# A change to a kernel

A Trainium2 kernel in raw Bass. Each change is traced through the code before it is run; then its result is given, and at the end why.

## The inputs

From the reference program:

~~~python
kernel_name = 'mk_prb_d2_jaxref_r8_2739e7'
~~~

The reference program's inputs, by name, type and shape:

~~~text
L0_attn_hidden_states: float32 [4, 512, 256]
L0_attn_w_qkv: float32 [768, 256]
L0_attn_b_qkv: float32 [768]
L0_attn_w_out: float32 [256, 256]
L0_attn_b_out: float32 [256]
L0_ffn_gate_weight: float32 [16, 256]
L0_ffn_w_gate: float32 [16, 256, 176]
L0_ffn_w_up: float32 [16, 256, 176]
L0_ffn_w_down: float32 [16, 176, 256]
L0_ffn_ws_gate: float32 [256, 352]
L0_ffn_ws_up: float32 [256, 352]
L0_ffn_ws_down: float32 [352, 256]
L1_attn_w_qkv: float32 [384, 256]
L1_attn_b_qkv: float32 [384]
L1_attn_w_out: float32 [256, 256]
L1_attn_b_out: float32 [256]
L1_ffn_W1: float32 [7, 256, 256]
L1_ffn_Wg: float32 [7, 256, 256]
L1_ffn_W2: float32 [7, 256, 256]
L1_ffn_Ws1: float32 [256, 256]
L1_ffn_Wsg: float32 [256, 256]
L1_ffn_Ws2: float32 [256, 256]
L1_ffn_gate_w: float32 [256, 7]
L1_ffn_gate_b: float32 [7]
L1_ffn_biases: float32 [7]
~~~

## The kernel

This version passes the check below. Parts that the changes do not touch are left out, as marked.

~~~python
import concourse.bass as bass
from concourse import mybir
from contextlib import ExitStack
P = 128
B, S, H = 4, 512, 256
T = B * S
TT = T // P
KH = H // P
QT = S // P
E0, TOP0, F0, FS0 = 16, 4, 176, 352
E1, TOP1, F1 = 7, 3, 256
NF0, G0 = 5, 5
NF1, G1 = 4, 4
WC = 2 * KH * P
WT = WC + H
WS = WT + P
NG, R, HD = 8, 4, 8
EPS = 1e-5
LN_COLS = 2 * (E0 + 1)
LN_COLS1 = 2 * (E1 + 1)
AW0 = KH * 3 * H + KH * H + KH * E0
AW1 = KH * (H + 2 * NG * HD) + KH * H + KH * (E1 + 1)
NSELQ = 2 * 4 * P
NSELK = 2 * NG * P
GATE_STEPS = 12
CF = P + 1 + E0 * E0 + E1 * E1 + R
BF = 6 + 3 + 2 * E1 + 2 * H
def program(nc, x_in, aw0_in, aw1_in, sel_in, ffn0_in, ffn1_in, const_in, bias_in, out):
# ... lines 29 to 31 left out
    with ctx:
# ... lines 33 to 40 left out
        wt = sb("wt", [P, T], f32r)
        raw = sb("raw", [P, NF0 * WS])
        awr = sb("awr", [P, max(2 * AW0, 2 * AW1 + NSELQ + NSELK)], f32r)
# ... lines 44 to 55 left out
        psum = ctx.enter_context(nc.psum_tensor("psum", [P, 8, 512], f32))
# ... lines 57 to 64 left out
        def carve(tensor):
            at = [0]
# ... lines 67 to 110 left out
        rec = tf(QT * R)
# ... lines 112 to 117 left out
        for nf in (NF0, NF1):
# ... lines 119 to 123 left out
        compared = [[work_f[:, a + i * n:a + (i + 1) * n] for i in range(2)]
# ... lines 125 to 127 left out
        s_raw, s_split, s_wh = sem("s_raw"), sem("s_split"), sem("s_wh")
        s_dve, s_xb, s_ve, s_rt = sem("s_dve"), sem("s_xb"), sem("s_ve"), sem("s_rt")
        s_xn, s_xnT, s_xh, s_xl = sem("s_xn"), sem("s_xnT"), sem("s_xh"), sem("s_xl")
        s_lg, s_ex, s_exd = sem("s_lg"), sem("s_ex"), sem("s_exd")
        s_gw, s_gt, s_wt = sem("s_gw"), sem("s_gt"), sem("s_wt")
        s_lc, s_g0, s_g1 = sem("s_lc"), sem("s_g0"), sem("s_g1")
        a_pj, a_hi, a_lo, a_vt, a_vx = sem("a_pj"), sem("a_hi"), sem("a_lo"), sem("a_vt"), sem("a_vx")
# ... lines 135 to 140 left out
        b_pj, b_kv, b_hi, b_lo, b_vt, b_va = (sem(n) for n in ("b_pj", "b_kv", "b_hi", "b_lo", "b_vt", "b_va"))
        b_sq, b_qs, b_sk, b_ks, b_sn, b_mx = (sem(n) for n in ("b_sq", "b_qs", "b_sk", "b_ks", "b_sn", "b_mx"))
        b_m1, b_m2, b_mt, b_qm, b_st, b_ex = (sem(n) for n in ("b_m1", "b_m2", "b_mt", "b_qm", "b_st", "b_ex"))
        b_km = sem("b_km")
        b_pv, b_ot, b_ox, b_rc, b_on, b_nt = (sem(n) for n in ("b_pv", "b_ot", "b_ox", "b_rc", "b_on", "b_nt"))
        b_nh, b_nl, b_o, b_y = (sem(n) for n in ("b_nh", "b_nl", "b_o", "b_y"))
        block = ctx.enter_context(nc.Block())
        SPLIT_A0 = 1
        SPLIT_F0 = SPLIT_A0
        SPLIT_A1 = SPLIT_F0 + G0 * NF0 + 1
# ... lines 151 to 158 stand in the diff
                sp.dma_start(x[:, b * QT:(b + 1) * QT, :],
                             x_in[b * S:(b + 1) * S, :].rearrange("(t p) h -> p t h", p=P)).then_inc(s_x[b], 16)
            sp.dma_start(const[:], const_in).then_inc(s_c, 16)
            sp.dma_start(bias[:], bias_in).then_inc(s_c, 16)
            sp.dma_start(raw[:, 0:AW0], aw0_in).then_inc(s_raw, 16)
            with sp.Fori(0, G0) as g:
                sp.wait_ge(s_split, g * NF0 + SPLIT_F0)
                sp.dma_start(raw[:], ffn0_in[bass.ts(g, P), :]).then_inc(s_raw, 16)
            sp.wait_ge(s_split, SPLIT_F0 + G0 * NF0)
            sp.dma_start(raw[:, 0:AW1], aw1_in).then_inc(s_raw, 16)
            sp.dma_start(raw[:, AW1:AW1 + NSELQ + NSELK], sel_in).then_inc(s_raw, 16)
            with sp.Fori(0, G1) as g:
                sp.wait_ge(s_split, g * NF1 + SPLIT_F1)
                sp.dma_start(raw[:, 0:NF1 * WS], ffn1_in[bass.ts(g, P), :]).then_inc(s_raw, 16)
            for b in range(B):
                sp.wait_ge(f_y[1], (G1 - 1) * B + b + 2)
# ... lines 175 to 178 left out
        def _(pool):
# ... lines 180 to 190 left out
            def add_bias(layer):
                pool.wait_ge(s_xn, (layer + 1) * TT)
                nc.gpsimd.tensor_tensor(x[:], x[:], bo[layer].unsqueeze(1).broadcast_to([P, TT, H]),
                                        ALU.add).then_inc(s_xb, 1)
            def split_tile(layer, f, wh):
                fw_hi, fw_lo = fw[layer]
                high(fw_hi[:, f, :], raw[:, f * WS:(f + 1) * WS]).then_inc(s_wh, 1)
                pool.wait_ge(s_wh, wh)
                nc.gpsimd.tensor_tensor(fw_lo[:, f, :], raw[:, f * WS:f * WS + WT],
                                        fw_hi[:, f, 0:WT].bitcast(f32), ALU.subtract).then_inc(s_split, 1)
# ... lines 201 to 208 left out
            for g in range(1, G0):
                pool.wait_ge(s_raw, g * 16 + 2 * 16)
                for f in range(NF0):
                    pool.wait_ge(f_dn[0], g * (B * NF0) + (f + 1 - NF0))
                    split_tile(0, f, g * NF0 + (1 + f + 1))
            pool.wait_ge(s_raw, (G0 + 3) * 16)
            high(awr[:, 0:AW1], raw[:, 0:AW1]).then_inc(s_wh, 1)
            pool.wait_ge(s_wh, 1 + G0 * NF0 + 1)
            high(awr[:, 2 * AW1:2 * AW1 + NSELQ + NSELK], raw[:, AW1:AW1 + NSELQ + NSELK])
            nc.gpsimd.tensor_tensor(awr[:, AW1:2 * AW1], raw[:, 0:AW1], awr[:, 0:AW1].bitcast(f32),
                                    ALU.subtract).then_inc(s_split, 1)
            for b in range(B):
                root(1, b)
            def key_copies(b, g):
                pool.wait_ge(b_ks, b * NG + (g + 1))
# ... lines 224 to 234 left out
            pool.wait_ge(s_raw, (G0 + 4) * 16)
# ... lines 236 to 241 left out
            for g in range(1, G1):
                pool.wait_ge(s_raw, g * 16 + (G0 + 4) * 16)
                for f in range(NF1):
                    pool.wait_ge(f_dn[1], g * (B * NF1) + (f + 1 - NF1))
                    split_tile(1, f, g * NF1 + (2 + G0 * NF0 + f + 1))
        @block.tensor
        def _(pe):
# ... lines 249 to 252 left out
            def tokens_t(layer, b):
                pe.wait_ge(s_xn, layer * TT + (b + 1) * QT)
                for k in range(KH):
                    for t in range(QT):
                        ins = nc.tensor.transpose(psum[:, xt_bank(layer, b, k), t * P:(t + 1) * P],
                                                  xn[:, b * QT + t, k * P:(k + 1) * P], ident)
                    ins.then_inc(s_xnT, 1)
            def logits(layer, b, o):
                gate_hi, gate_lo = (w0_hi[2], w0_lo[2]) if layer == 0 else (w1_hi[2], w1_lo[2])
                tok = slice(b * S, (b + 1) * S)
                for k in range(KH):
                    ins = mm3(o, gate_hi[k], gate_lo[k], xt_hi[:, k, tok], xt_lo[:, k, tok], k == 0, k == KH - 1)
                ins.then_inc(s_lg, 1)
# ... lines 266 to 272 left out
            def to_tokens(bank, y_hi, y_lo, w_hi, w_lo, first, last):
                for t in range(QT):
                    tok = slice(t * P, (t + 1) * P)
                    ins = mm3(psum[:, bank + t // 2, (t % 2) * H:(t % 2 + 1) * H], y_hi[:, tok], y_lo[:, tok],
                              w_hi, w_lo, first and t % 2 == 0, last and t % 2 == 1)
                return ins
# ... lines 279 to 288 stand in the diff
                rows = LN_COLS1 if layer else LN_COLS
                def up(j, g, g_off):
                    k, f = j // nf, j % nf
                    pe.wait_ge(s_split, g * nf + (split0 + f + 1 + g_off * nf))
                    if not (isinstance(g, int) and j < 2):
                        pe.wait_ge(h, g * nt + (j - 1 + g_off * nt))
                    tok = slice(k * S, (k + 1) * S)
                    for c in range(2):
                        for i in range(KH):
# ... lines 298 to 303 stand in the diff
                    k, f = j // nf, j % nf
                    pe.wait_ge(lo, g * nt + (j + 1))
                    if f == 0:
                        pe.wait_ge(yf, g * B + (k + 1))
                    to_tokens(6, h_hi[:, j % 4, :], h_lo[:, j % 4, :], fw_hi[:, f, WC:WT], fw_lo[:, f, WC:WT],
                              f == 0, f == nf - 1).then_inc(dn, 1)
                up(0, 0, 0)
                up(1, 0, 0)
                with pe.Fori(0, groups - 1) as g:
# ... lines 313 to 318 left out
                for j in range(nt):
                    if j + 2 < nt:
                        up(j + 2, groups - 1, 0)
# ... lines 322 to 333 left out
            def values_by_key0(b1):
# ... lines 335 to 340 left out
            def attention0(b, last):
                pe.wait_ge(a_lo, b * 4 + 4)
                for t in range(QT):
                    if t == 2:
                        pe.wait_ge(a_y, b + 1)
                    for i in range(KH):
                        q = slice(t * P, (t + 1) * P)
                        ins = mm3(psum[:, t, :], qk_hi[:, i, q], qk_lo[:, i, q], qk_hi[:, 2 + i, :],
                                  qk_lo[:, 2 + i, :], i == 0, i == KH - 1)
                    ins.then_inc(a_sc, 1)
# ... lines 351 to 359 stand in the diff
                if not last:
                    project0(4, 6, b + 1, 2)
# ... lines 362 to 367 left out
                if not last:
# ... lines 369 to 375 left out
            pe.wait_ge(s_split, SPLIT_A0)
            pe.wait_ge(s_xl, 4)
            project0(0, 4, 0, 0)
            tokens_t(0, B - 1)
            for b in range(B):
                if b % 2 == 0:
                    pe.wait_ge(s_xl, 6 + b)
                logits(0, b, psum[:, 4 + b, :])
# ... lines 384 to 388 left out
            pe.wait_ge(a_lo, 4)
            with pe.Fori(0, B - 1) as b:
# ... lines 391 to 399 stand in the diff
                    ins = mm3(o, w1_hi[0][:, i, n * P:(n + 1) * P], w1_lo[0][:, i, n * P:(n + 1) * P],
                              xt_hi[:, i, bass.ts(b1, S)], xt_lo[:, i, bass.ts(b1, S)], i == 0, i == KH - 1)
                ins.then_inc(b_pj, 1)
            def values_by_key(o):
                for t in range(QT):
                    ins = nc.tensor.transpose(o[:, t * P:(t + 1) * P], kv[:, t * P:(t + 1) * P], ident)
                ins.then_inc(b_vt, 1)
            def stack_q(g):
                nc.tensor.matmul(psum[:, 0, :], selq[:, 0, g % 4, :], qc_hi[:, g % NG // 4, :], start=True, stop=False)
                nc.tensor.matmul(psum[:, 0, :], selq[:, 1, g % 4, :], qc_lo[:, g % NG // 4, :],
                                 start=False, stop=True).then_inc(b_sq, 1)
            def stack_k(g):
                nc.tensor.matmul(psum[:, 0, :], selk[0:64, 0, g % NG, :], kc_hi[0:64, :], start=True, stop=False)
                nc.tensor.matmul(psum[:, 0, :], selk[0:64, 1, g % NG, :], kc_lo[0:64, :],
                                 start=False, stop=True).then_inc(b_sk, 1)
            def scores(b, g, i):
                if not (isinstance(b, int) and b * NG + g == 0 and i < 2):
# ... lines 417 to 428 left out
            def values(b, g, t):
# ... lines 430 to 432 left out
                if t == 0 and g == 0:
                    pe.wait_ge(b_va, b + 1)
# ... lines 435 to 449 left out
            TRANSPOSED = (0, 1, 3, 4, 8, 9, 12, 14)
            VALUED = (6, 10)
# ... lines 452 to 457 stand in the diff
                            pe.wait_ge(b_km, b * NG + (s + 1))
                    if front:
# ... lines 460 to 462 left out
                    if back:
                        if i in TRANSPOSED:
# ... lines 465 to 504 stand in the diff
                    maxima_t(b, s)
                if back:
                    values(b, s - 1, QT - 1)
            def sequence(b, last):
# ... lines 509 to 514 stand in the diff
                outputs_t(b, NG - 1)
# ... lines 516 to 551 stand in the diff
                        ins = nc.tensor.transpose(psum[:, 2 * b + k, t * P:(t + 1) * P],
                                                  on[:, b * QT + t, k * P:(k + 1) * P], ident)
                    ins.then_inc(b_nt, 1)
            for b in range(B):
                tok = slice(b * S, (b + 1) * S)
                pe.wait_ge(b_nl, 2 * b + 2)
                for i in range(KH):
# ... lines 559 to 566 stand in the diff
                return nc.scalar.copy(o, i)
            def high_parts(layer, b):
                for k in range(KH):
                    act.wait_ge(s_xnT, layer * 2 * B + b * KH + k + 1)
                    copy(xt_hi[:, k, b * S:(b + 1) * S], psum[:, xt_bank(layer, b, k), :]).then_inc(s_xh, 1)
# ... lines 572 to 576 left out
            def logits(layer, b, o):
                act.wait_ge(s_lg, layer * B + b + 1)
                copy(lt[layer][:, b, :], o).then_inc(s_lt, 1)
            def gating_exp(ne, count, n):
                act.wait_ge(s_ex, count)
                nc.scalar.activation(pr[:, 0:n, 0:ne], pr[:, 0:n, 0:ne], ACT.Exp).then_inc(s_exd, 1)
# ... lines 583 to 589 stand in the diff
                def group(g, norms):
                    for j in range(nt):
                        act.wait_ge(gu, g * nt + (j + 1))
                        nc.scalar.activation(sg[:, j % 2, :], psum[:, j % 2, :], ACT.Silu).then_inc(s, 1)
                        act.wait_ge(h, g * nt + (j + 1))
                        copy(h_hi[:, j % 4, :], hh[:, j % 2, :]).then_inc(hi, 1)
                        if norms and nf < j < nt - nf and j % nf == 3:
                            normalised(1, j // nf - 1)
                with act.Fori(0, groups - 1) as g:
                    group(g, False)
                group(groups - 1, layer == 0)
            for b in range(B):
# ... lines 602 to 608 stand in the diff
                for n in range(4):
                    act.wait_ge(a_pj, b1 * 6 + (n + 1))
                    nc.scalar.activation(qk_hi[:, n, :], psum[:, o0 + n, :], ACT.Identity, bias=bq0[:, n:n + 1]).then_inc(a_hi, 1)
            def values_projected(b1, o0):
                for n in (4, 5):
                    act.wait_ge(a_pj, b1 * 6 + (n + 1))
                    nc.scalar.activation(vt[:, n - 4, :], psum[:, o0 + n - 4, :], ACT.Identity, bias=bq0[:, n:n + 1]).then_inc(a_vt, 1)
            def values_by_key0(b1):
                for c in range(2):
                    act.wait_ge(a_vx, b1 * 2 + (c + 1))
                    copy(v_hi[:, 2 * c:2 * c + 2, :], psum[:, 6 + c, :].rearrange("p (t h) -> p t h", h=H)).then_inc(a_vh, 1)
            def attention0(b, last):
# ... lines 621 to 624 left out
                if not last:
                    projections(b + 1, 4)
                for t in range(QT):
                    act.wait_ge(a_pt, b * QT + (t + 1))
                    copy(p_hi[:, :, t * P:(t + 1) * P], psum[:, 4 + t, :].rearrange("p (c q) -> p c q", q=P)).then_inc(a_ph, 1)
                gating_exp(E0, b + 1, QT)
                if not last:
                    values_projected(b + 1, 2)
                for c in range(KH):
                    act.wait_ge(a_cx, b * 2 + (c + 1))
                    copy(c_hi[:, c, :], psum[:, c, :]).then_inc(a_ch, 1)
                if not last:
# ... lines 637 to 639 left out
            high_parts(0, B - 1)
            for b in range(B):
                logits(0, b, psum[:, 4 + b, :])
            values_projected(0, 4)
            values_by_key0(0)
            with act.Fori(0, B - 1) as b:
                attention0(b, False)
# ... lines 647 to 654 stand in the diff
                    nc.scalar.activation(kv[:], o, ACT.Identity, bias=bq1[:, 2:3]).then_inc(b_kv, 1)
                    nc.scalar.activation(kc_hi[:], o, ACT.Identity, bias=bq1[:, 2:3]).then_inc(b_hi, 1)
            def stack_q(b, g):
                act.wait_ge(b_sq, b * NG + (g + 1))
                copy(qs[g % 2], psum[:, 0, :]).then_inc(b_qs, 1)
            def stack_k(b, g):
                act.wait_ge(b_sk, b * NG + (g + 1))
                if g >= 1:
                    act.wait_ge(b_km, b * NG + g)
                nc.scalar.activation(ks, psum[:, 0, :], ACT.Identity, bias=kone).then_inc(b_ks, 1)
            def stage(b, s, last):
                back, stacks = s >= 1, not (last and s >= NG - 1)
                following = not last and s >= 1
                if last and s == NG:
                    gating_exp(E1, B + 1, TT)
                for t in range(QT):
                    if back:
                        g = s - 1
                        for h in range(2):
                            act.wait_ge(b_st, b * (2 * NG * QT) + ((g * QT + t) * 2 + h + 1))
                            if g * QT + t >= 2:
                                act.wait_ge(b_pv, b * (NG * QT) + (g * QT + t - 1))
                            nc.scalar.activation(pt[t % 2][:, 2 * h:2 * h + 2, :], psum[:, 3 + 2 * h:5 + 2 * h, :],
                                                 ACT.Exp, scale=float(HD) ** -0.5).then_inc(b_ex, 1)
                    if following and s == NG - 1:
                        if t == 0:
                            compact(2, b + 1, psum[:, 0, :])
                        if t == 1:
                            stack_q(b, s + 1)
                        if t == 2:
                            stack_k(b, s + 1)
                    elif stacks:
                        if t == 0:
                            stack_q(b, s + 1)
                        if t == 1:
                            stack_k(b, s + 1)
                        if t == 2 and following and s in (NG - 3, NG - 2):
                            compact(s - (NG - 3), b + 1, psum[:, 0, :])
                if back:
                    act.wait_ge(b_pv, b * (NG * QT) + s * QT)
                    if s >= 2:
                        act.wait_ge(b_ox, b * NG + (s - 1))
                    copy(ot[:], psum[:, 7, :]).then_inc(b_ot, 1)
# ... lines 698 to 715 stand in the diff
            for s in range(1, NG + 1):
                stage(B - 1, s, True)
            gating_weights(1)
            for n in range(2 * B):
                act.wait_ge(b_nt, n + 1)
                b, k = n // KH, n % KH
                copy(on_hi[:, k, b * S:(b + 1) * S], psum[:, n, :]).then_inc(b_nh, 1)
            feed_forward(1, NF1, G1)
        @block.vector
        def _(dve):
# ... lines 726 to 750 left out
            def low_parts(layer, b):
                for k in range(KH):
                    dve.wait_ge(s_xh, layer * 2 * B + b * KH + k + 1)
                    tok = slice(b * S, (b + 1) * S)
                    v.tensor_tensor(xt_lo[:, k, tok], psum[:, xt_bank(layer, b, k), :], xt_hi[:, k, tok].bitcast(f32),
                                    ALU.subtract).then_inc(s_xl, 1)
            def take_logits(layer, ne):
# ... lines 758 to 762 left out
                logits = psum[:, 4:8, :].rearrange("p b (t e) -> p (b t) e", e=P)[:, :, 0:ne]
                if layer == 0:
                    v.tensor_copy(lg[:, :, 0:ne], logits).then_inc(s_lc, 1)
                else:
                    v.tensor_tensor(lg[:, :, 0:ne], logits, gate_b.unsqueeze(1).broadcast_to([P, TT, ne]),
                                    ALU.add).then_inc(s_lc, 1)
                dve.wait_ge(s_lc, layer + 1)
            def gating(layer, ne, top, count, tiles, n, chain, base):
                step = [0]
                assert layer == 1 or n == QT
# ... lines 773 to 776 left out
                ne1 = ne + 1
                l, p, rk = lg[:, tiles, 0:ne], pr[:, 0:n, 0:ne], rank[:, 0:n, 0:ne]
                if layer == 0:
                    l = rank[:, QT:2 * QT, 0:ne]
                sm5, sm6, sm7 = (rs[:, i, 0:n] for i in (5, 6, 7))
                col = lambda c: c.unsqueeze(2).broadcast_to([P, n, ne])
                def exponents():
                    if layer == 0:
# ... lines 785 to 791 stand in the diff
                    then(v.tensor_tensor(p, p, col(sm7), ALU.mult))
                    ca, cb = (c[:, 0:n * ne * ne].rearrange("p (t a b) -> p t a b", a=ne, b=ne) for c in compared[layer])
                    if layer == 1:
                        then(v.tensor_tensor(l, p, route_b.unsqueeze(1).broadcast_to([P, n, ne]), ALU.add))
                    low = (low0, low1)[layer].rearrange("p (a b) -> p a b", b=ne).unsqueeze(1).broadcast_to([P, n, ne, ne])
                    other = l.unsqueeze(2).broadcast_to([P, n, ne, ne])
                    own = l.unsqueeze(3).broadcast_to([P, n, ne, ne])
                    v.tensor_tensor(ca, other, own, ALU.is_gt)
# ... lines 800 to 805 stand in the diff
                    if layer == 1:
                        then(v.reduce_sum(sm6, p, AX.X))
                        then(v.reciprocal(sm7, sm6))
                        then(v.tensor_tensor(p, p, col(sm7), ALU.mult))
                    g = gw[:, 0:TT * 2 * ne1].rearrange("p (t c) -> p t c", c=2 * ne1)[:, tiles, :]
# ... lines 811 to 817 stand in the diff
            def feed_forward(layer, nf, groups):
                gu, s, sp_, h, hi, lo, dn, yf = (q[layer] for q in (f_gu, f_s, f_p, f_h, f_hi, f_lo, f_dn, f_y))
                nt = B * nf
                v.memset(rs[:, 7, 0:1], 0.0).then_inc(yf, 1)
                def add_outputs(g, k):
                    dve.wait_ge(dn, g * nt + (k + 1) * nf)
                    add_to_tokens(slice(k % B * QT, (k % B + 1) * QT), 6).then_inc(yf, 1)
                def group(g, first, norms):
                    for j in range(nt):
                        dve.wait_ge(s, g * nt + (j + 1))
                        v.tensor_tensor(su[:, j % 2, :], sg[:, j % 2, :], psum[:, 2 + j % 2, :], ALU.mult).then_inc(sp_, 1)
                        dve.wait_ge(sp_, g * nt + (j + 1))
                        v.tensor_tensor(hh[:, j % 2, :], su[:, j % 2, :], psum[:, 4 + j % 2, :], ALU.mult).then_inc(h, 1)
                        if j % nf == 1 and (j > nf or not first):
                            add_outputs(g, j // nf - 1)
                        dve.wait_ge(hi, g * nt + (j + 1))
                        v.tensor_tensor(h_lo[:, j % 4, :], hh[:, j % 2, :], h_hi[:, j % 4, :].bitcast(f32),
                                        ALU.subtract).then_inc(lo, 1)
                        if norms and j > nf and j % nf == 2:
                            moments(1, j // nf - 1)
                            root(1, j // nf - 1)
                group(0, True, False)
                with dve.Fori(1, groups - 1) as g:
                    group(g, False, False)
                group(groups - 1, False, layer == 0)
                if layer == 0:
                    low_parts(1, 0)
                add_outputs(groups - 1, B - 1)
# ... lines 846 to 851 stand in the diff
                    dve.wait_ge(a_hi, b1 * 4 + (n + 1))
                    v.scalar_tensor_tensor(out=qk_lo[:, n, :], in0=psum[:, o0 + n, :], scalar=bq0[:, n:n + 1],
                                           in1=qk_hi[:, n, :].bitcast(f32), op0=ALU.add, op1=ALU.subtract).then_inc(a_lo, 1)
            for b in range(B):
                dve.wait_ge(s_x[b], 16)
# ... lines 857 to 870 stand in the diff
            take_logits(0, E0)
            def values_by_key0(b1):
                for c in range(2):
                    dve.wait_ge(a_vh, b1 * 2 + (c + 1))
                    v.tensor_tensor(v_lo[:, 2 * c:2 * c + 2, :], psum[:, 6 + c, :].rearrange("p (t h) -> p t h", h=H),
                                    v_hi[:, 2 * c:2 * c + 2, :].bitcast(f32), ALU.subtract).then_inc(a_vl, 1)
            def attention0(b, last):
# ... lines 878 to 882 left out
                for t in range(QT):
                    dve.wait_ge(a_e, b * QT + (t + 1))
                    v.reciprocal(sm[:, 3, t:t + 1], sm[:, 2, t:t + 1]).then_inc(a_r, 1)
                    dve.wait_ge(a_r, b * QT + (t + 1))
# ... lines 887 to 906 stand in the diff
            values_by_key0(0)
            dve.wait_ge(s_xb, 1)
            with dve.Fori(0, B - 1) as b:
# ... lines 910 to 924 stand in the diff
                else:
                    v.tensor_tensor(kc_lo[:], kv[:], kc_hi[:].bitcast(f32), ALU.subtract).then_inc(b_lo, 1)
            def values_by_key(b1, o):
                dve.wait_ge(b_vt, b1 + 1)
                v.tensor_copy(va[:, :, :, 0:HD], o.rearrange("p (t c) -> p t c", c=P)[:, :, 64:128]
                              .rearrange("p t (g d) -> p t g d", d=HD)).then_inc(b_va, 1)
            def normalise(b, g):
                dve.wait_ge(b_ox, b * NG + (g + 1))
                o = psum[:, 0, :].rearrange("p (q c) -> p q c", c=32)
                v.reciprocal(rec[:].unsqueeze(2), o[:, :, HD:HD + 1]).then_inc(b_rc, 1)
                dve.wait_ge(b_rc, b * NG + (g + 1))
                v.tensor_tensor(on[:, bass.ts(b, QT), g * 32:(g + 1) * 32].rearrange("p t (r d) -> p t r d", d=HD),
                                o[:, :, 0:HD].rearrange("p (t r) d -> p t r d", r=R),
                                rec[:].rearrange("p (t r) -> p t r", r=R).unsqueeze(3).broadcast_to([P, QT, R, HD]),
                                ALU.mult).then_inc(b_on, 1)
# ... lines 940 to 958 stand in the diff
                    if s >= 1:
                        dve.wait_ge(b_mt, b * NG + s)
                    m = mx[:, s % 2, :].unsqueeze(2)
                    z = mz[:].rearrange("p t r c -> p (t r) c")
                    v.tensor_scalar(z[:, :, 24:25], m, -1.0, None, ALU.mult).then_inc(b_m1, 1)
                    dve.wait_ge(b_m1, b * NG + (s + 1))
                    v.scalar_tensor_tensor(out=z[:, :, 25:26], in0=m, scalar=-1.0, in1=z[:, :, 24:25].bitcast(f32),
# ... lines 966 to 979 stand in the diff
                normalise(b, NG - 1)
                values_by_key(b + 1, psum[:, 0, :])
            for s in range(1, NG + 1):
                stage(B - 1, s, True)
            normalise(B - 1, NG - 1)
            for n in range(2 * B):
                dve.wait_ge(b_nh, n + 1)
                b, k = n // KH, n % KH
                v.tensor_tensor(on_lo[:, k, b * S:(b + 1) * S], psum[:, n, :], on_hi[:, k, b * S:(b + 1) * S].bitcast(f32),
                                ALU.subtract).then_inc(b_nl, 1)
            dve.wait_ge(s_xb, 2)
            for b in range(B):
                dve.wait_ge(b_o, b + 1)
                add_to_tokens(slice(b * QT, (b + 1) * QT), 2 * b).then_inc(b_y, 1)
            feed_forward(1, NF1, G1)
# ... lines 995 to 1068 left out
~~~

## The check

Each version is built for the chip and then run in the instruction-level simulator with its race detector on. The run must end, and the outputs must be finite and agree with the reference within bounds. A version can fail by a data race, a semaphore race, a deadlock, NaN or inf, wrong values, a read of memory that it has not written, or a refusal by the build. The simulator fills memory that was never written with NaN and refuses most reads of bytes that still belong to an earlier tile.

## Change 1, to the kernel above

~~~diff
--- before.py
+++ after.py
@@ -151,8 +151,10 @@
         SPLIT_F1 = SPLIT_A1
         def xt_bank(layer, b, k):
             return 2 * k + b if layer == 1 and b < 2 else 2 * b + k
-        def outputs_at(s, following):
-            return 13 if following and s in (NG - 3, NG - 2, NG - 1) else 10
+        def turns(s, following):
+            if following and s == NG - 1:
+                return {"project": 2, "stack_q": 5, "stack_k": 9, "outputs": 12}
+            return {"stack_q": 2, "stack_k": 5, "outputs": 9, "project": 11}
         @block.sync
         def _(sp):
             for b in range(B):
@@ -279,10 +281,10 @@
             def gating_transposes(layer, cols):
                 pe.wait_ge(s_gw, B + layer)
                 for t in range(TT):
-                    ins = nc.tensor.transpose(psum[:, 4 + t // 4, (t % 4) * P:(t % 4 + 1) * P],
+                    ins = nc.tensor.transpose(psum[:, 4 - layer + t // 4, (t % 4) * P:(t % 4 + 1) * P],
                                               gw[:, t * cols:t * cols + P].bitcast(f32), ident)
                 ins.then_inc(s_gt, 1)
-            def feed_forward(layer, nf, groups, split0):
+            def feed_forward(layer, nf, groups, split0, free):
                 gu, h, lo, dn, yf = (s[layer] for s in (f_gu, f_h, f_lo, f_dn, f_y))
                 fw_hi, fw_lo = fw[layer]
                 nt = B * nf
@@ -298,6 +300,9 @@
                             col = (c * KH + i) * P
                             mm3(psum[:, 2 * c + j % 2, :], fw_hi[:, f, col:col + P], fw_lo[:, f, col:col + P],
                                 xt_hi[:, i, tok], xt_lo[:, i, tok], i == 0, i == KH - 1)
+                    if isinstance(g, int) and j == 0:
+                        pe.wait_ge(s_wt, layer + 1)
+                        free()
                     nc.tensor.matmul(psum[:, 4 + j % 2, :], fw_hi[0:rows, f, WT:WS], wt[0:rows, tok],
                                      start=True, stop=True).then_inc(gu, 1)
                 def down(j, g):
@@ -351,9 +356,10 @@
                 pe.wait_ge(a_vl, b * 2 + 2)
                 if not last:
                     project0(0, 4, b + 1, 4)
-                    pe.wait_ge(a_lo, b * 4 + 8)
                 for t in range(QT):
                     pe.wait_ge(a_p, b * QT + (t + 1))
+                    if not last:
+                        pe.wait_ge(a_lo, b * 4 + (5 + t))
                     for c in range(QT):
                         ins = nc.tensor.transpose(psum[:, 4 + t, c * P:(c + 1) * P], prob[:, t, c * P:(c + 1) * P], ident)
                     ins.then_inc(a_pt, 1)
@@ -391,9 +397,8 @@
                 attention0(b, False)
             attention0(B - 1, True)
             gating_transposes(0, LN_COLS)
-            pe.wait_ge(s_wt, 1)
             pe.wait_ge(a_y, B + 1)
-            feed_forward(0, NF0, G0, SPLIT_F0)
+            feed_forward(0, NF0, G0, SPLIT_F0, lambda: None)
             NP, NQ = NG * QT * R, NG * QT
             def project(n, b1, o):
                 for i in range(KH):
@@ -452,6 +457,7 @@
             def stage(b, s, last):
                 front, back, stacks = not (last and s == NG), s >= 1, not (last and s >= NG - 1)
                 following = not last and s >= 1
+                turn = turns(s, following)
                 for i in range(QT * R):
                     if i == 0:
                         if front:
@@ -465,40 +471,38 @@
                             scores_t(b, s - 1, TRANSPOSED.index(i))
                         if i in VALUED:
                             values(b, s - 1, VALUED.index(i))
-                    if i == 2:
-                        if s == 1:
-                            pe.wait_ge(b_on, b * NG + 1)
-                        if following and s == NG - 1:
-                            project(2, b + 1, psum[:, 0, :])
-                        elif stacks:
-                            if s == 0:
-                                pe.wait_ge(b_ks, 1)
-                            stack_q(s + 1)
-                    if i == 7:
-                        if following and s == NG - 1:
+                    projects = following and NG - 3 <= s < NG
+                    if i == 2 and s == 1:
+                        pe.wait_ge(b_on, b * NG + 1)
+                    if i == turn["project"] and projects:
+                        if s < NG - 1:
+                            pe.wait_ge(b_on, b * NG + s)
+                        project(s - (NG - 3), b + 1, psum[:, 0, :])
+                    if i == turn["stack_q"] and stacks:
+                        if s == 0:
+                            pe.wait_ge(b_ks, 1)
+                        if projects and s == NG - 1:
                             pe.wait_ge(b_hi, b * 3 + 6)
-                            stack_q(s + 1)
-                        elif stacks:
-                            pe.wait_ge(b_qs, b * NG + (s + 2))
-                            stack_k(s + 1)
-                    if i == 11:
-                        if following and s == NG - 1:
-                            pe.wait_ge(b_qs, b * NG + (s + 2))
+                        stack_q(s + 1)
+                    if i == turn["stack_k"] and stacks:
+                        pe.wait_ge(b_qs, b * NG + (s + 2))
+                        if projects and s == NG - 1:
                             pe.wait_ge(b_lo, b * 3 + 6)
-                            stack_k(s + 1)
-                        elif following and s in (NG - 3, NG - 2):
-                            pe.wait_ge(b_ks, b * NG + (s + 2))
-                            project(s - (NG - 3), b + 1, psum[:, 0, :])
-                    if i == outputs_at(s, following) and s >= 2:
-                        if following and s in (NG - 3, NG - 2):
-                            pe.wait_ge(b_lo, b * 3 + (s - (NG - 3) + 4))
-                        elif stacks:
+                        stack_k(s + 1)
+                    if i == turn["outputs"] and s >= 2:
+                        if stacks:
                             pe.wait_ge(b_ks, b * NG + (s + 2))
                         outputs_t(b, s - 2)
+                    if s == 0 and i in (3, 6, 9, 12):
+                        n = (3, 6, 9, 12).index(i)
+                        pe.wait_ge(s_xl, 2 * B + (6 if n < 2 else 8))
+                        logits(1, n, psum[:, 4 + n, :])
                 if back:
                     values(b, s - 1, 2)
                 if front:
-                    if s >= 2:
+                    if following and s in (NG - 3, NG - 2):
+                        pe.wait_ge(b_lo, b * 3 + (s - (NG - 3) + 4))
+                    elif s >= 2:
                         pe.wait_ge(b_on, b * NG + s)
                     else:
                         pe.wait_ge(b_ks, b * NG + (s + 2))
@@ -509,6 +513,7 @@
                 for s in range(1, NG + 1):
                     stage(b, s, last)
                 if last:
+                    gating_transposes(1, LN_COLS1)
                     pe.wait_ge(b_on, b * NG + NG)
                 else:
                     pe.wait_ge(b_qm, b * NG + (NG + 1))
@@ -516,36 +521,32 @@
                 if not last:
                     pe.wait_ge(b_on, b * NG + (NG + 1))
                     values_by_key(psum[:, 0, :])
-            for b in range(1, B - 1):
-                tokens_t(1, b)
+            tokens_t(1, 1)
+            tokens_t(1, 2)
             pe.wait_ge(s_split, SPLIT_A1)
+            pe.wait_ge(s_xl, 2 * B + 2)
+            project(2, 0, psum[:, 0, :])
+            project(0, 0, psum[:, 2, :])
             pe.wait_ge(s_xl, 2 * B + 4)
-            for n in range(3):
-                project(n, 0, psum[:, 1 + n, :])
-            tokens_t(1, B - 1)
-            pe.wait_ge(s_xl, 2 * B + 6)
-            logits(1, 0, psum[:, 4, :])
+            project(1, 0, psum[:, 1, :])
+            pe.wait_ge(b_lo, 1)
+            stack_k(0)
+            pe.wait_ge(b_kv, 1)
+            values_by_key(psum[:, 3, :])
+            pe.wait_ge(b_ks, 1)
             pe.wait_ge(b_lo, 3)
             stack_q(0)
-            logits(1, 1, psum[:, 5, :])
+            tokens_t(1, B - 1)
             pe.wait_ge(b_qs, 1)
-            stack_k(0)
-            pe.wait_ge(b_kv, 1)
-            values_by_key(psum[:, 1, :])
-            pe.wait_ge(s_xl, 2 * B + 8)
-            logits(1, 2, psum[:, 6, :])
-            logits(1, 3, psum[:, 7, :])
+            stage(0, 0, False)
             logits_by_token(1)
-            pe.wait_ge(b_va, 1)
-            stage(0, 0, False)
             pe.wait_ge(s_lc, 2)
             with pe.Fori(0, B - 1) as b:
                 sequence(b, False)
             sequence(B - 1, True)
-            gating_transposes(1, LN_COLS1)
             pe.wait_ge(b_on, B * NG + 1)
             for b in range(B):
-                if b == 2:
+                if b == 1:
                     pe.wait_ge(s_wt, 2)
                 for k in range(KH):
                     for t in range(QT):
@@ -559,8 +560,8 @@
                     ins = to_tokens(2 * b, on_hi[:, i, tok], on_lo[:, i, tok], w1_hi[1][:, i, :], w1_lo[1][:, i, :],
                                     i == 0, i == KH - 1)
                 ins.then_inc(b_o, 1)
-            pe.wait_ge(b_y, B)
-            feed_forward(1, NF1, G1, SPLIT_F1)
+            pe.wait_ge(b_y, 2)
+            feed_forward(1, NF1, G1, SPLIT_F1, lambda: pe.wait_ge(b_y, B))
         @block.scalar
         def _(act):
             def copy(o, i):
@@ -583,7 +584,7 @@
             def gating_weights(layer):
                 act.wait_ge(s_gt, layer + 1)
                 rows = LN_COLS1 if layer else LN_COLS
-                copy(wt[0:rows, :].rearrange("p (a b) -> p a b", a=B), psum[0:rows, 4:8, :]).then_inc(s_wt, 1)
+                copy(wt[0:rows, :].rearrange("p (a b) -> p a b", a=B), psum[0:rows, 4 - layer:8 - layer, :]).then_inc(s_wt, 1)
             def feed_forward(layer, nf, groups):
                 gu, s, h, hi = (q[layer] for q in (f_gu, f_s, f_h, f_hi))
                 nt = B * nf
@@ -602,7 +603,7 @@
                 normalised(0, b)
                 if b >= 1:
                     high_parts(0, b - 1)
-                if b == 1:
+                if b == 2:
                     act.wait_ge(s_raw, 16)
                     copy(awr[:, 0:AW0], raw[:, 0:AW0]).then_inc(s_wh, 1)
             def projections(b1, o0):
@@ -647,8 +648,8 @@
             attention0(B - 1, True)
             gating_weights(0)
             feed_forward(0, NF0, G0)
-            def compact(n, b1, o):
-                act.wait_ge(b_pj, b1 * 3 + (n + 1))
+            def compact(n, b1, o, at=None):
+                act.wait_ge(b_pj, b1 * 3 + ((n if at is None else at) + 1))
                 if n < 2:
                     nc.scalar.activation(qc_hi[:, n, :], o, ACT.Identity, bias=bq1[:, n:n + 1]).then_inc(b_hi, 1)
                 else:
@@ -698,18 +699,19 @@
             high_parts(1, 0)
             normalised(1, B - 2)
             high_parts(1, 1)
+            compact(2, 0, psum[:, 0, :], 0)
+            compact(0, 0, psum[:, 2, :], 1)
+            high_parts(1, 2)
             normalised(1, B - 1)
-            high_parts(1, 2)
-            for n in range(3):
-                compact(n, 0, psum[:, 1 + n, :])
+            stack_k(0, 0)
+            compact(1, 0, psum[:, 1, :], 2)
+            stack_q(0, 0)
             high_parts(1, 3)
+            stack_q(0, 1)
             logits(1, 0, psum[:, 4, :])
-            stack_q(0, 0)
-            logits(1, 1, psum[:, 5, :])
-            stack_k(0, 0)
-            logits(1, 2, psum[:, 6, :])
-            logits(1, 3, psum[:, 7, :])
-            stage(0, 0, False)
+            stack_k(0, 1)
+            for b in range(1, B):
+                logits(1, b, psum[:, 4 + b, :])
             with act.Fori(0, B - 1) as b:
                 for s in range(1, NG + 1):
                     stage(b, s, False)
@@ -785,7 +787,7 @@
                         then(v.tensor_copy(l, lg[:, tiles, 0:ne]))
                     then(v.reduce_max(sm5, l, AX.X))
                     v.tensor_tensor(p, l, col(sm5), ALU.subtract).then_inc(s_ex, 1)
-                def weights():
+                def comparisons():
                     dve.wait_ge(s_exd, count)
                     then(v.reduce_sum(sm6, p, AX.X))
                     then(v.reciprocal(sm7, sm6))
@@ -800,6 +802,8 @@
                     then(v.tensor_tensor(cb, other, own, ALU.is_equal))
                     then(v.tensor_tensor(cb, cb, low, ALU.mult))
                     then(v.tensor_tensor(ca, ca, cb, ALU.add))
+                def weights():
+                    ca = compared[layer][0][:, 0:n * ne * ne].rearrange("p (t a b) -> p t a b", a=ne, b=ne)
                     then(v.tensor_reduce(rk, ca, AX.X, ALU.add))
                     then(v.tensor_scalar(rk, rk, float(top), None, ALU.is_lt))
                     then(v.tensor_tensor(p, p, rk, ALU.mult))
@@ -811,7 +815,7 @@
                     then(v.tensor_scalar(g[:, :, 0:ne], p, 1.0, None, ALU.mult))
                     v.tensor_tensor(g[:, :, ne1:ne1 + ne], p, g[:, :, 0:ne].bitcast(f32), ALU.subtract).then_inc(s_gw, 1)
                     return step[0]
-                return exponents, weights
+                return exponents, comparisons, weights
             def add_to_tokens(tiles, bank):
                 return v.tensor_tensor(x[:, tiles, :], x[:, tiles, :],
                                        psum[:, bank:bank + 2, :].rearrange("p c (t h) -> p (c t) h", h=H), ALU.add)
@@ -846,6 +850,7 @@
                 if layer == 0:
                     dve.wait_ge(yf, groups * B + 1)
                     moments(1, B - 1)
+                    low_parts(1, 1)
                     root(1, B - 1)
             def projections(b1, o0):
                 for n in range(4):
@@ -857,14 +862,13 @@
                 moments(0, b)
                 if b >= 1:
                     root(0, b - 1)
-                if b >= 2:
-                    low_parts(0, b - 2)
-                if b == 2:
-                    dve.wait_ge(s_wh, 1)
-                    v.tensor_tensor(awr[:, AW0:2 * AW0], raw[:, 0:AW0], awr[:, 0:AW0].bitcast(f32),
-                                    ALU.subtract).then_inc(s_split, 1)
+            low_parts(0, 0)
             root(0, B - 1)
-            low_parts(0, B - 2)
+            low_parts(0, 1)
+            dve.wait_ge(s_wh, 1)
+            v.tensor_tensor(awr[:, AW0:2 * AW0], raw[:, 0:AW0], awr[:, 0:AW0].bitcast(f32),
+                            ALU.subtract).then_inc(s_split, 1)
+            low_parts(0, 2)
             dve.wait_ge(s_c, 32)
             projections(0, 0)
             low_parts(0, B - 1)
@@ -887,20 +891,21 @@
                     v.tensor_scalar(prob[:, t, :], prob[:, t, :], sm[:, 3, t:t + 1], None, ALU.mult).then_inc(a_p, 1)
                 if not last:
                     projections(b + 1, 4)
-                exponents, weights = gating(0, E0, TOP0, b + 1, bass.ts(b, QT), QT, s_g0, b * GATE_STEPS)
+                exponents, comparisons, weights = gating(0, E0, TOP0, b + 1, bass.ts(b, QT), QT, s_g0, b * GATE_STEPS)
                 exponents()
                 for t in range(QT):
                     dve.wait_ge(a_ph, b * QT + (t + 1))
                     q = slice(t * P, (t + 1) * P)
                     v.tensor_tensor(p_lo[:, :, q], psum[:, 4 + t, :].rearrange("p (c q) -> p c q", q=P),
                                     p_hi[:, :, q].bitcast(f32), ALU.subtract).then_inc(a_pl, 1)
-                steps = weights()
-                assert steps == GATE_STEPS, steps
+                comparisons()
                 for c in range(KH):
                     dve.wait_ge(a_ch, b * 2 + (c + 1))
                     v.tensor_tensor(c_lo[:, c, :], psum[:, c, :], c_hi[:, c, :].bitcast(f32), ALU.subtract).then_inc(a_cl, 1)
                 if not last:
                     values_by_key0(b + 1)
+                steps = weights()
+                assert steps == GATE_STEPS, steps
                 dve.wait_ge(a_o, b + 1)
                 add_to_tokens(bass.ts(b, QT), 2).then_inc(a_y, 1)
             v.memset(sm[:, 3, 0:1], 0.0).then_inc(a_y, 1)
@@ -910,15 +915,13 @@
                 attention0(b, False)
             attention0(B - 1, True)
             feed_forward(0, NF0, G0)
-            for b in range(1, B - 1):
-                low_parts(1, b)
             def clear():
                 then(v.memset(va[:], 0.0))
                 v.memset(va[:, :, :, HD:HD + 1], 1.0)
                 then(v.memset(mz[:].bitcast(mybir.dt.uint32), 0))
             NP = NG * QT * R
-            def compact(n, b1, o):
-                dve.wait_ge(b_hi, b1 * 3 + (n + 1))
+            def compact(n, b1, o, at=None):
+                dve.wait_ge(b_hi, b1 * 3 + ((n if at is None else at) + 1))
                 if n < 2:
                     v.scalar_tensor_tensor(out=qc_lo[:, n, :], in0=o, scalar=bq1[:, n:n + 1],
                                            in1=qc_hi[:, n, :].bitcast(f32), op0=ALU.add, op1=ALU.subtract).then_inc(b_lo, 1)
@@ -940,19 +943,20 @@
             def stage(b, s, last):
                 front, following = not (last and s == NG), not last and s >= 1
                 if not front:
-                    exponents, weights = gating(1, E1, TOP1, B + 1, slice(0, TT), TT, s_g1, 0)
+                    exponents, comparisons, weights = gating(1, E1, TOP1, B + 1, slice(0, TT), TT, s_g1, 0)
                     exponents()
+                    comparisons()
                     weights()
-                out_at = outputs_at(s, following) + 1
+                turn = turns(s, following)
                 for i in range(QT * R):
                     if front:
                         dve.wait_ge(b_sn, b * NP + (s * QT * R + i + 1))
                         v.reduce_max(mx[:, s % 2, i:i + 1], psum[:, 1 + i % 2, :], AX.X).then_inc(b_mx, 1)
-                    if following and i == 4 and s == NG - 1:
+                    if following and i == turn["project"] + 2 and s == NG - 1:
                         compact(2, b + 1, psum[:, 0, :])
-                    if following and i == 12 and s in (NG - 3, NG - 2):
+                    if following and i == turn["project"] + 2 and s in (NG - 3, NG - 2):
                         compact(s - (NG - 3), b + 1, psum[:, 0, :])
-                    if i == out_at and s >= 2:
+                    if i == turn["outputs"] + 1 and s >= 2:
                         normalise(b, s - 2)
                 if front:
                     dve.wait_ge(b_mx, b * NP + (s + 1) * QT * R)
@@ -966,14 +970,16 @@
                                            op0=ALU.mult, op1=ALU.subtract).then_inc(b_m2, 1)
                     dve.wait_ge(b_mt, b * NG + (s + 1))
                     v.tensor_tensor(qm[s % 2], psum[:, 0, :], qs[s % 2].bitcast(f32), ALU.add).then_inc(b_qm, 1)
-            for n in range(3):
-                compact(n, 0, psum[:, 1 + n, :])
+            compact(2, 0, psum[:, 0, :], 0)
+            compact(0, 0, psum[:, 2, :], 1)
+            clear()
+            compact(1, 0, psum[:, 1, :], 2)
+            v.memset(rec[:], 0.0).then_inc(b_on, 1)
+            values_by_key(0, psum[:, 3, :])
+            low_parts(1, B - 2)
             low_parts(1, B - 1)
-            v.memset(rec[:], 0.0).then_inc(b_on, 1)
-            clear()
-            values_by_key(0, psum[:, 1, :])
+            stage(0, 0, False)
             take_logits(1, E1)
-            stage(0, 0, False)
             with dve.Fori(0, B - 1) as b:
                 for s in range(1, NG + 1):
                     stage(b, s, False)
~~~

### Trace

**Step 1. Hunks in order.**
- `turns` replaces `outputs_at`: issue slots for stack_q, stack_k, outputs and project, all in PSUM bank 0.
- `gating_transposes`: layer 1 moves to banks 3..6. PE `feed_forward` gains `free` and the `s_wt` wait.
- PE `attention0`: `a_lo` is waited per tile. The layer 0 `s_wt` wait moves.
- PE `stage`: new slots, `b_on` before project, logits inside s == 0, end wait on `b_lo`.
- `sequence`: layer 1 gating transposes move in.
- PE layer 1 start: project order 2, 0, 1 into banks 0, 2, 1; stack_k before stack_q; values_by_key in bank 3.
- Tail: `s_wt` at b == 1, `b_y` 2, then B inside `free`.
- ACT: gating copy banks, `awr` copy at b == 2, `compact(at)`, layer 1 start order.
- DVE: gating split into comparisons and weights, `low_parts(1, 1)` earlier, layer 0 start order, `clear` earlier, slots, layer 1 start.

**Step 2. Layer 0 start: a cycle?** ACT runs normalised 0, 1, high 0, normalised 2, high 1, `awr` copy, normalised 3, high 2. DVE issues roots 0..2 in its loop, then low 0, root 3, low 1, the `s_wh` wait, split, low 2. Low 0 needs high 0, which needs only root 1. Low 1 needs high 1, after root 2. Low 2 needs normalised 3, whose root 3 is already issued. `s_xl` still counts tokens in order, so 4 frees banks 0..3 for `project0(0, 4, 0, 0)`. Could a Pool increment satisfy `s_split >= 1`? SP waits `g * NF0 + SPLIT_F0`, which is 1 at g = 0, before the DMA that feeds Pool's first FFN split. The increments stay ordered.

**Step 3. `attention0`.** Projection n lands in bank 4+n, and its DVE reader makes `a_lo` b*4+5+n. The transpose of tile t writes bank 4+t after `a_lo, b * 4 + (5 + t)`: at b = 0, t = 0 that is 5; at t = 3 it is 8. Bank and count match. ACT's read comes before, through `a_hi`.

**Step 4. Gating split.** `comparisons` leaves `ca`; `weights` rebuilds the same view with the same n and ne. The `step` closure is shared, so the total remains 12 as asserted. Between them now stand the writes of `c_lo` and `v_lo`. Can these overlap `compared[0]`, a slice of `work_f`? The carving is left out. For `v_lo`, the earlier code already ran the comparisons of b+1 while PE could be reading that `v_lo`, so sharing would have raced there. For `c_lo` the printed lines do not decide. Values in `p` and `rank` are not named by the interposed writes.

**Step 5. End of layer 0.** DVE `low_parts(1, 1)` waits for ACT high 1, after normalised 2. Root 2 was issued at j = 17 in the last group, and `tokens_t(1, 1)` follows PE's last down. Root 3 comes after, and ACT asks for normalised 3 only after high 2. This order has no cycle.

**Step 6. Layer 1 start, banks.** Transposes use banks 0,2 for b = 0; 1,3 for b = 1; 4,5; 6,7. `s_xl` 10 frees 0 and 2 for project 2 and project 0. `s_xl` 12 frees 1 and 3 for project 1 and values_by_key. stack_k(0) in bank 0 waits `b_lo` 1: DVE compact(2) follows `b_hi` 1, so ACT has read bank 0. stack_q(0) waits `b_ks` 1 and `b_lo` 3, which covers both qc halves. `at` gives `b_pj` and `b_hi` targets 1, 2, 3 in the new order.

Scores 0 and 1 in banks 1 and 2 skip their wait. Bank 1 was last read by compact(1), `b_lo` 3; bank 2 by compact(0), `b_lo` 2. Both are waited. The dropped `b_va` wait protected bank 1, now unused by values. Bank 3 is rewritten only after `s_lc` 2, and DVE's `take_logits` follows its read. The first values use keeps `pe.wait_ge(b_va, b + 1)`.

**Step 7. Layer 1 start, progress.** ACT: compact 2, compact 0, high 2, normalised 3, stack_k 0, compact 1, stack_q 0, high 3, stack_q 1, logits 0, stack_k 1, logits 1..3. PE reaches stack_k 0 without needing ACT's compact 1: only `b_lo` 1. DVE's compact(1) may wait, and PE's later `b_lo` 3 then follows. `tokens_t(1, 3)` needs normalised 3, already earlier on ACT. In stage 0 PE issues stack_q(1) at i = 2, logits 0 at 3 after `s_xl` 14 (banks 4,5 free), stack_k(1) at 5 after `b_qs` 2, logits 1 at 6, then logits 2,3 after 16. ACT's order agrees. DVE finishes both low parts before its stage, so the reducers do not starve these.

`clear`, `qs` and `ks` now may be written before `tokens_t(1, 3)` reads `xn`. Whether their storage overlaps `xn` is left out; no printed line shows it.

**Step 8. Steady stages.** At s = 5: stack_q(6) at 2, stack_k(6) at 5, outputs(3) at 9 after `b_ks` b*8+7, project at 11 after `b_on` b*8+5. The initial memset plus normalise 0..3 makes exactly 5. DVE normalises at 10 and compacts at 13; scores 11 to 13 need only earlier maxima. ACT compacts after t = 2 exponentials, whose scores came at 8 and 9. The end wait is `b_lo` b*3+4, the first compact of b+1, so bank 0 is free for maxima. s = 6 gives 6 and b*3+5.

At s = 7: project 2, stack_q 5 after `b_hi` b*3+6. DVE's compact(2) reads `kv`, not PSUM, so that suffices for bank 0, and the qc low parts were waited at earlier stage ends. stack_k 9 has `b_lo` b*3+6; outputs 12 waits `b_ks`; normalise at 13 makes b*8+7, the end wait. In the last batch `stacks` is false at 7 and 8, and outputs fall at 9 with normalise at 10, both loops agreeing.

**Step 9. Layer 1 weights and tail.** Transposes into banks 3..6 follow values of the last tile; its own wait lies in left-out lines, but it consumes the last exponentials. ACT copies `4 - layer:8 - layer`, the same banks, after its bank 7 copy. Batch 0 outputs transpose into banks 0,1; batch 1 begins at bank 2, with `s_wt` 2 before bank 3. In the FFN, `b_y` 2 frees banks 0..3; up(0) writes 0 and 2, and before bank 4 it waits `s_wt` and `free`, `b_y` 4. `gu` rises only after that, so ACT cannot start early. Integer g with j == 0 happens once. For layer 0, the `s_wt` 1 wait precedes its first bank 4 write and `wt` read.

**Step 10. Weighing.** No printed line yields a fault. The riskiest visible new access is project into bank 0 at slot 11 right after outputs; `pe.wait_ge(b_on, b * NG + s)` closes it with an exact count. The residue is storage sharing in unseen carving (`c_lo` with `compared`, earlier `clear`). The forecast is that the version passes.

Verdict before the run: it passes the check (chance of passing: 81 in 100).

### Result

The version passed the check.

## Why change 1 passed

A near version failed with a data race:

~~~text
PsumBankConflict: PSUM bank conflict (core 0): DVE READ(psum) and the earlier PE WRITE(psum) both use PSUM bank 0, partitions 0-31, and nothing orders them: the earlier instruction is PE instruction #3718 and engine DVE is only synchronized with PE instructions through #3707.
Prior Instruction I-3407 :  PE Matmult out=[dt.float32@psum_set:[[4096, 128], [1, 512]]] in=[dt.float32r@xt_hi_set:R[PE_tmp_2934][[4096, 128], [1, 512]], dt.float32r@awr_set+1696:[[5664, 128], [1, 128]]] start_tensor_calc=False stop_tensor_calc=True tile_size=(128, 128) tile_position=(0, 0)  update:S[b_pj]++1
[cut]
~~~

From that version to this one:

~~~diff
--- before.py
+++ after.py
@@ -472,5 +472,5 @@
                         if i in VALUED:
                             values(b, s - 1, VALUED.index(i))
-                    projects = following and s >= NG - 3
+                    projects = following and NG - 3 <= s < NG
                     if i == 2 and s == 1:
                         pe.wait_ge(b_on, b * NG + 1)
@@ -478,5 +478,5 @@
                         if s < NG - 1:
                             pe.wait_ge(b_on, b * NG + s)
-                        project((s - (NG - 3)) % 3, b + 1, psum[:, 0, :])
+                        project(s - (NG - 3), b + 1, psum[:, 0, :])
                     if i == turn["stack_q"] and stacks:
                         if s == 0:
~~~

The fragile place is PSUM bank 0 in the attention stages of layer 1, where stacks, projections, outputs and maxima take turns. It holds because the project turn is limited at both ends: `projects = following and NG - 3 <= s < NG`. The stage loop runs to s = NG = 8, where `turns` gives project slot 11. In the near version `s >= NG - 3` admitted s = 8, and `(s - (NG - 3)) % 3` turned index 3 into 0, so PE projected again. `if s < NG - 1` skips the `b_on` wait there, while outputs went to bank 0 at slot 9 and DVE's `normalise` reads it at trip 10.

The message fits: a PE matmul on `xt_hi` and `awr` that updates `b_pj` writes bank 0, and a DVE read of bank 0 is ordered only through #3707, before #3718. The reader is likely `normalise(b, 6)`; the message does not name it.

At s = 5 and 6 the waits need `b_on` b*8+5 and b*8+6, exactly 1 for the memset plus 4 or 5 normalises. Three projections per batch also match the `b_pj` base `b1 * 3`; a fourth would shift later targets (the near version issued one, but its message reports only the race). The PSUM page supplies the rule: two engines on one bank and quadrant must be ordered. For the project turn at s = 5 and 6, the printed waits show that they are; the body of `outputs_t` is left out.

On a chip. No chip run of this version is shown, and a pass in the simulator leaves that open.

The trace in hindsight. The forecast was right. Step 8 decided it, with correct counts for `b_on` and `b_lo` at s = 5, 6 and 7. Its gap is s = 8 in the batches before the last: it treats 8 only for "the last batch", so the bound `s < NG`, the very condition that the near version lacked, is never quoted. Step 10 accordingly names the `b_on` wait, which s = 8 would skip. Steps 4 and 7 left storage sharing (`c_lo` with `compared`, early `clear`, `qs`, `ks` against `xn`) to unseen carving, and step 9 a wait in left-out lines; the pass settles these for the simulator only.

To carry over. When issue slots in one shared PSUM bank are rewritten as a condition on the stage, evaluate it for every stage including the final s = NG, and check that each admitted write has both its wait on the last reader and a consumer.
